# Ordering and widening the GpSimd filler memsets between the indirect gathers of a GNN layer kernel

A Trainium2 kernel in raw Bass, reviewed for correctness before it was run.

## The reference

~~~python
import numpy as np
import jax
import jax.numpy as jnp
def _softmax(x, axis=-1):
    return jax.nn.softmax(x, axis=axis)
def _gelu(x):
    return jax.nn.gelu(x, approximate=True)
def _silu(x):
    return jax.nn.silu(x)
def _sigmoid(x):
    return jax.nn.sigmoid(x)
def _layernorm(x, axis=-1, eps=1e-05):
    m = jnp.mean(x, axis=axis, keepdims=True)
    v = jnp.var(x, axis=axis, keepdims=True)
    return (x - m) / jnp.sqrt(v + eps)
def _scatter_add(tgt, idx, src, axis=0):
    return tgt.at[idx].add(src)
def _segment_sum(src, seg, n):
    return jax.ops.segment_sum(src, seg, n)
kernel_name = 'mk_gnn_preln_d1_gnn_r8_57709c'
def setup_inputs(seed: int=0):
    np.random.seed(seed)
    _w = jnp.asarray
    def _rec_inputs():
        import jax
        import jax.numpy as jnp
        _gk = jax.random.key(seed)
        x = -0.0003713 + 1 * jax.random.normal(jax.random.fold_in(_gk, 1), (12500, 128), jnp.float32)
        src = jax.random.randint(jax.random.fold_in(_gk, 2), (200000,), 0, 12500, jnp.int32)
        dst = jax.random.randint(jax.random.fold_in(_gk, 3), (200000,), 0, 12500, jnp.int32)
        _o = jnp.argsort(dst, stable=True)
        src = src[_o]
        dst = dst[_o]
        return (x, src, dst)
    x, src, dst = _rec_inputs()
    def _L0_gnn_setup():
        import jax, jax.numpy as jnp
        import numpy as np
        N, E, D, H = (12500, 75000, 128, 512)
        key = jax.random.key(seed)
        ks = jax.random.split(key, 9)
        s = 0.05
        return {'z': jax.random.normal(ks[0], (N, D), dtype=jnp.float32), 'edge_index': jax.random.randint(ks[1], (2, E), 0, N, dtype=jnp.int64), 'Wg': jax.random.normal(ks[2], (D, D), dtype=jnp.float32) * s, 'Ws': jax.random.normal(ks[3], (D, D), dtype=jnp.float32) * s, 'bg': jnp.zeros((D,), dtype=jnp.float32), 'W1': jax.random.normal(ks[4], (D, H), dtype=jnp.float32) * s, 'b1': jnp.zeros((H,), dtype=jnp.float32), 'W2': jax.random.normal(ks[5], (H, H), dtype=jnp.float32) * s, 'b2': jnp.zeros((H,), dtype=jnp.float32), 'W3': jax.random.normal(ks[6], (H, D), dtype=jnp.float32) * s, 'b3': jnp.zeros((D,), dtype=jnp.float32)}
    _L0_gnn_all = _L0_gnn_setup()
    _L0_gnn_in = {k: v for k, v in _L0_gnn_all.items() if k in ('Wg', 'Ws', 'bg', 'W1', 'b1', 'W2', 'b2', 'W3', 'b3')}
    del _L0_gnn_all
    return {'x': x, 'src': src, 'dst': dst, 'L0_gnn_Wg': _L0_gnn_in['Wg'], 'L0_gnn_Ws': _L0_gnn_in['Ws'], 'L0_gnn_bg': _L0_gnn_in['bg'], 'L0_gnn_W1': _L0_gnn_in['W1'], 'L0_gnn_b1': _L0_gnn_in['b1'], 'L0_gnn_W2': _L0_gnn_in['W2'], 'L0_gnn_b2': _L0_gnn_in['b2'], 'L0_gnn_W3': _L0_gnn_in['W3'], 'L0_gnn_b3': _L0_gnn_in['b3']}
def reference(x, src, dst, L0_gnn_Wg, L0_gnn_Ws, L0_gnn_bg, L0_gnn_W1, L0_gnn_b1, L0_gnn_W2, L0_gnn_b2, L0_gnn_W3, L0_gnn_b3):
    import jax
    import jax.numpy as jnp
    def _L0_gnn_ref(z, edge_index, Wg, Ws, bg, W1, b1, W2, b2, W3, b3):
        import jax, jax.numpy as jnp
        import numpy as np
        N, E, D, H = (12500, 75000, 128, 512)
        src, dst = (edge_index[0], edge_index[1])
        n = z.shape[0]
        msgs = z[src]
        agg = jax.ops.segment_sum(msgs, dst, num_segments=n)
        deg = jax.ops.segment_sum(jnp.ones((src.shape[0],), z.dtype), dst, num_segments=n)
        agg = agg / jnp.maximum(deg, 1.0)[:, None]
        h = jax.nn.relu(agg @ Wg + z @ Ws + bg)
        h = jnp.tanh(h @ W1 + b1)
        h = jnp.tanh(h @ W2 + b2)
        return h @ W3 + b3
    edge_index = jnp.stack([src, dst])
    h = jnp.maximum(_layernorm(x, axis=-1), 0.0)
    x = x + _L0_gnn_ref(h, edge_index, L0_gnn_Wg, L0_gnn_Ws, L0_gnn_bg, L0_gnn_W1, L0_gnn_b1, L0_gnn_W2, L0_gnn_b2, L0_gnn_W3, L0_gnn_b3)
    return x
_drawn_inputs = setup_inputs
def setup_inputs(seed=0):
    import zlib
    import numpy as np
    out = dict(_drawn_inputs(seed))
    spreads = {'L0_gnn_bg': (0.0, 0.1),
     'L0_gnn_b1': (0.0, 0.1),
     'L0_gnn_b2': (0.0, 0.1),
     'L0_gnn_b3': (0.0, 0.1)}
    factors = {}
    for name, (base, spread) in spreads.items():
        noise = np.random.default_rng([zlib.crc32(name.encode()), seed]).standard_normal(out[name].shape)
        drawn = base * np.exp(spread * noise) if base else spread * noise
        out[name] = jnp.asarray(drawn.astype(out[name].dtype))
    for name, factor in factors.items():
        out[name] = (out[name] * factor).astype(out[name].dtype)
    return out
~~~

## The kernel before

This version failed with a data race:

~~~text
RaceCondition: Single-core race (core 0)
WRITE(breath) without proper synchronization with prior op WRITE(breath) which is Pool instruction #52, but this WRITE is only synchronized with Pool instructions through #50.
Prior Instruction I-614 :  PL Memset out=[dt.float32@breath_set:[[128, 128], [1, 128]]] mode=Const constant=0 
Current Instruction I-618 :  PL Memset out=[dt.float32@breath_set:[[128, 128], [1, 128]]] mode=Const constant=0 
~~~

Parts that the change does not touch are left out, as marked.

~~~python
from contextlib import ExitStack
import numpy as np
import concourse.bass as bass
from concourse import mybir
ALU = mybir.AluOpType
ACT = mybir.ActivationFunctionType
AX = mybir.AxisListType
F32 = mybir.dt.float32
F16 = mybir.dt.float16
I32 = mybir.dt.int32
P = 128
TP = 127
ROWS = 22
ROWS_OF = 98
LAST_OF = 54
POOL_ROWS = 8
GT = 8
RG = 8
RING = RG * GT
RW = 258
LOT = 1
FIRST_LOTS = 12
BLK = 256
SUB = 128
W = 18
REACH = 22
PB = 24
EXTRA_BEHIND = ()
TH = 18
UT = 2 * TH
UCH = 2
CT = TH // UCH
CQ = TH // 4
COUNTED = [*range(CQ), *range(2 * CQ, TH // 2)]
HALF = P // 2
PIECE = 6
WIDEST = 7
WSLOTS = 4
FIRST_UC = 100
PAIRS_BETWEEN = (1, 1, 2, 1, 2, 2, 1, 2, 1, 1, 2, 1, 2, 1, 1, 2)
PAIRS_ALONE = (2, 2, 2, 2, 2, 2, 2, 2, 2, 2, 2, 1, 0, 0, 0, 0)
AHEAD = 18
CARRY_SLOT = 6
TURN_SLOT = 13
CARRY_ALONE = 3
ARENA = 29320
SCALE = 1024.0
FAR = 32.0
EPS = 1e-5
def at(eng, sem, value):
    if not isinstance(value, int) or value > 0:
        eng.wait_ge(sem, value)
def wait_alone(eng, sem, value, passed):
    eng.wait_ge(sem, value)
    eng.sem_inc(passed)
def gnn_program(nc, x, src, dst, Wg, Ws, bg, W1, b1, W2, b2, W3, b3, out):
    N, D = x.shape
    E = src.shape[0]
    H = W1.shape[1]
    HC = H // P
    NT = BLK // P
    TILES = -(-E // P)
    BLOCKS = -(-N // BLK)
    SUBS = BLOCKS * NT
    UNITS = BLOCKS - PB
    STEPS = PB * NT
    GROUPS = 2 * STEPS + 1
    LOTS = GROUPS * GT // LOT
    LOTS_HELD = RING // LOT
    STEP_LOTS = 2 * GT // LOT
    TC = -(-ROWS_OF // ROWS)
    SPREAD = ((0, TP // 16 * 16), (TP // 16 * 16, TP))
    IC = -(-TILES // P)
    STRIP = IC * P
    FULLQ = E // STRIP
    ODD = E % STRIP
    TB = -(-IC // 4)
    PAD_FROM = FULLQ // 32 * 32
    OFF = 2 * N
    MEAN_BUFS = 4
    HI = ROWS_OF // 2
    HG = HI + HI % 2
    PAIRS = -(-HI // 2)
    NP = 2 * WSLOTS
    PIECES = [(p * PIECE, (p + 1) * PIECE if p < NP - 1 else HI) for p in range(NP)]
    UT0 = PB * BLK * E // (N * P) - 20
    UC = IC * P - UT0
    assert D == P and UNITS - 2 + len(EXTRA_BEHIND) == PB - 1 and 1 < (EXTRA_BEHIND or (3,))[0] and (EXTRA_BEHIND or (3,))[-1] < UNITS - 1
    assert TP * ROWS_OF + LAST_OF == N and ODD and TC >= 5 and 2 * HI <= P and ROWS_OF % 2 == 0 and ROWS % 2 == 0 and TP == P - 1
    assert max(hi - lo for lo, hi in PIECES) == WIDEST and PAIRS == 2 + sum(PAIRS_BETWEEN) == 2 + sum(PAIRS_ALONE) and len(PAIRS_BETWEEN) == HC * HC
    assert RG == 8 and TILES > 3 * 512 and TILES - 512 * 3 <= 512
    assert 8 * GROUPS - W == 16 * (STEPS - 1) - 16 + REACH
    def window_first(s):
        return 16 * s - 16
    def is_unit(m):
        return m >= PB
    PERIODS, EXTRA, ORDER, pool = [((), [])], {}, [], 0
    for n in range(1, UNITS):
        if n == 1:
            PERIODS.append(((0, 1), [PB]))
        else:
            PERIODS.append(((2 * pool + 2, 2 * pool + 3), [pool, PB + n - 1]))
            pool += 1
        ORDER += PERIODS[n][1]
        if n in EXTRA_BEHIND:
            EXTRA[n] = ((2 * pool + 2, 2 * pool + 3), pool)
            ORDER.append(pool)
            pool += 1
    LAST_UNIT, LAST_POOL = len(ORDER), len(ORDER) + 1
    ORDER += [BLOCKS - 1, PB - 1]
    PLACE = {m: k for k, m in enumerate(ORDER)}
    assert sorted(ORDER) == list(range(BLOCKS))
    with ExitStack() as ctx:
        def sb(name, shape, dt):
            return ctx.enter_context(nc.sbuf_tensor(name, shape, dt))
        def sem(name):
            return ctx.enter_context(nc.semaphore(name))
        table = nc.dram_tensor("h_table", (BLOCKS * BLK, 2 * D), F16, kind="Internal").ap()
        codes_dram = nc.dram_tensor("unit_codes", (HI, P), F16, kind="Internal").ap()
        wg = sb("wg", [P, D], F32)
        ws = sb("ws", [P, D], F32)
        w1 = sb("w1", [P, H], F32)
        w2 = sb("w2", [P, HC, H], F32)
        w3 = sb("w3", [P, HC, D], F32)
        bgc = sb("bgc", [P, 1], F32)
        b1c = sb("b1c", [P, HC], F32)
        b2c = sb("b2c", [P, HC], F32)
        b3_rows = sb("b3_rows", [P, D], F32)
        ident = sb("ident", [P, P], F32)
        ident16 = sb("ident16", [P, P], F16)
        ones32 = sb("ones32", [1, P], F32)
        ones16 = sb("ones16", [P, P], F16)
        ones_col = sb("ones_col", [P, 1], F32)
        threshold = sb("threshold", [P, 1], F32)
        base_tab = sb("base_tab", [P, SUBS], F32)
        iota16 = sb("iota16", [P, P], F16)
        node16 = sb("node16", [P, BLK], F16)
        code_ptr = sb("code_ptr", [P, 2], F32)
        before16 = sb("before16", [P, P], F16)
        eps = sb("eps", [P, 1], F32)
        breath = sb("breath", [P, P], F32)
        primed = sb("primed", [P, 1], F32)
        dense = sb("dense", [P, (2 * HC + 3) * BLK + NT * D], F32)
        ring = sb("ring", [P, RING * RW], F16)
        ring_tiles = ring[:].rearrange("p (t w) -> p t w", w=RW)
        STAGED = 2 * IC * P
        stage = ring[:, 0:2 * STAGED].bitcast(I32).rearrange("p (k c e) -> p k c e", k=2, c=IC)
        stage_rows = ring[:, 0:2 * STAGED].bitcast(I32).rearrange("p (k e) -> p k e", k=2)
        stagef = ring[:, RING * RW - 2 * STAGED:].bitcast(F32).rearrange("p (k c e) -> p k c e", k=2, c=IC)
        idx_all = sb("idx_all", [P, IC * P], I32)
        dst_all = sb("dst_all", [P, IC * P], F32)
        idx_by_chunk = idx_all[:].rearrange("p (q c) -> p c q", c=IC)
        dst_by_chunk = dst_all[:].rearrange("p (q c) -> p c q", c=IC)
        begun = sb("begun", [P, 1], F32)
        reach_row = dense[0:1, 2 * GT * P:2 * GT * P + SUBS]
        first_row = dense[0:1, 2 * GT * P + SUBS:2 * GT * P + 2 * SUBS]
        lead_row = sb("lead_row", [1, SUBS], I32)
        unit_reach = dense[0:1, 2 * GT * P + 2 * SUBS:2 * GT * P + 2 * SUBS + NT * UNITS]
        unit_row = sb("unit_row", [1, NT * UNITS], I32)
        general_idx = sb("general_idx", [P, 1], I32)
        counts = sb("counts", [P, SUBS], F32)
        total = sb("total", [P, 1], F32)
        weight = sb("weight", [P, 2], F32)
        sub_share = sb("sub_share", [P, 2], F32)
        high_part = sb("high_part", [P, 2, D], F32)
        unit_weight = sb("unit_weight", [P, NT], F32)
        unit_share = sb("unit_share", [P, NT], F32)
        unit_high = high_part
        mean_rows = sb("mean_rows", [P, MEAN_BUFS + NT, D], F32)
        group_all = sb("group_all", [P, UC], F16)
        code_all = sb("code_all", [P, UC], F16)
        inside = sb("inside", [P, UT], F32)
        outside = sb("outside", [P, UT], F32)
        earlier_sum = outside
        group16 = sb("group16", [P, 2 * UT], F16)
        carry16 = sb("carry16", [P, NT, HG], F16)
        q_sb = sb("q_sb", [P, P], F32)
        qlT = sb("qlT", [P, P], F16)
        general = sb("general", [1, 1], I32)
        xin = sb("xin", [P, ROWS_OF, D], F32)
        tab = xin[:].bitcast(F16)
        arena = sb("arena", [P, ARENA], F16)
        A_LB = HI * RW
        A_COUNT = A_LB + UT * HG
        A_EARLIER = A_COUNT + UT // 2 * HG
        A_PAY = A_EARLIER + NT * TH * TH
        A_OHR = A_PAY + 2 * UT * HI
        A_W = A_OHR + 2 * NT * CT * HALF
        unit_msgs = arena[:, 0:A_LB].rearrange("p (g w) -> p g w", w=RW)
        codes = arena[:, A_W - HI * P:A_W]
        hits = arena[:, A_LB:A_COUNT].rearrange("p (t g) -> p t g", g=HG)
        hits_by_half = arena[:, A_LB:A_COUNT].rearrange("p (h t g) -> p h t g", h=NT, g=HG)
        hits_by_count = arena[:, A_LB:A_COUNT].rearrange("p (h s x) -> p h s x", h=NT, s=2)
        counted = arena[:, A_COUNT:A_EARLIER].rearrange("p (h x) -> p h x", h=NT)
        group_count = arena[:, A_COUNT:A_EARLIER].rearrange("p (h t g) -> p h t g", h=NT, g=HG)
        earlier = arena[:, A_EARLIER:A_PAY].rearrange("p (h d t) -> p h d t", h=NT, t=TH)
        earlier_by_sum = arena[:, A_EARLIER:A_PAY].rearrange("p (h s x) -> p h s x", h=NT, s=2)
        oh_pay = arena[:, A_PAY:A_OHR].rearrange("p (t k g) -> p t k g", k=2, g=HI)
        group_rows = group16[:].rearrange("p (h k t) -> p h k t", h=NT, k=2)
        group_of = group_rows[:, :, 1]
        group_before = bass.AP(tensor=group_of.tensor, offset=0, ap=[group_of.ap[0], [2 * TH, NT], [1, TH], [1, TH]])
        oh_rank = arena[:, A_OHR:A_W].rearrange("p (b h t w) -> p b h t w", b=2, h=NT, t=CT)
        wide = arena[:, A_W:A_W + WSLOTS * WIDEST * BLK].rearrange("p (s g d) -> p s g d", s=WSLOTS, d=BLK)
        wide_l = arena[:, A_W:A_W + WSLOTS * WIDEST * BLK].rearrange("p (s g j w) -> p s g j w", s=WSLOTS, g=WIDEST, j=2)
        assert A_EARLIER <= A_W - HI * P and A_PAY <= A_W - HI * P + PIECE * P and A_OHR <= A_W - HI * P + 6 * PIECE * P
        assert A_OHR + NT * CT * HALF <= A_W - HI * P + PIECES[6][1] * P
        assert HG % 2 == 0 and TH % 2 == 0 and A_W + WSLOTS * WIDEST * BLK <= ARENA
        hval = arena[:, 4 * ROWS * 13:4 * ROWS * 13 + 4 * ROWS * (D + 2)].bitcast(F32).rearrange("p (s r d) -> p s r d", s=2, r=ROWS)
        SPLIT = 2 * max(FIRST_UC, UC - FIRST_UC)
        split = [arena[:, k * SPLIT:(k + 1) * SPLIT].bitcast(I32) for k in range(6)]
        split_first = [arena[:, A_PAY + 2 * k * FIRST_UC:A_PAY + 2 * (k + 1) * FIRST_UC].bitcast(I32) for k in range(6)]
        assert 6 * SPLIT <= A_LB and FIRST_UC < UC and 4 * ROWS * (13 + D + 2) <= A_LB and 12 * FIRST_UC <= A_OHR - A_PAY
        norm = arena[:, 0:4 * ROWS * 13].bitcast(F32)
        stats = norm[:, 0:12 * ROWS].rearrange("p (s r k) -> p s r k", s=2, k=6)
        pair_sums = norm[:, 12 * ROWS:16 * ROWS].rearrange("p (s r k) -> p s r k", s=2, k=2)
        apart, variance = (norm[:, k * ROWS:(k + 2) * ROWS].rearrange("p (s r) -> p s r", s=2) for k in (16, 18))
        sdev, scale, shift = (norm[:, k * ROWS:(k + 2) * ROWS].rearrange("p (s r) -> p s r", s=2) for k in (20, 22, 24))
        onehot = sb("onehot", [P, 2, W, P], F16)
        mask = onehot[:].rearrange("p b j w -> p (b j w)")[:, 0:TILES]
        own_pair = sb("own_pair", [P, 3, 2, BLK], F16)
        hown_odd = sb("hown_odd", [P, BLK], F32)
        xblk = sb("xblk", [P, 3, NT, D], F32)
        SLOTS = 3
        h2T = dense[:, 0:HC * BLK].rearrange("p (c n) -> p c n", c=HC)
        h3T = dense[:, HC * BLK:2 * HC * BLK].rearrange("p (c n) -> p c n", c=HC)
        hownT, meanT, h1T = (dense[:, (2 * HC + k) * BLK:(2 * HC + k + 1) * BLK] for k in range(3))
        count = arena[:, 0:2 * BLK].bitcast(F32)
        share = arena[:, 2 * BLK:4 * BLK].bitcast(F32)
        gen_tblk = arena[:, 4 * BLK:4 * BLK + NT * 2 * D].rearrange("p (t d) -> p t d", t=NT)
        hown = [hownT, hown_odd[:]]
        iota = dense[:, 0:BLK]
        oblk = dense[:, (2 * HC + 3) * BLK:].rearrange("p (t d) -> p t d", t=NT)
        banks = ctx.enter_context(nc.psum_tensor("banks", [P, 8, 512], F32))
        flat_ps = banks[:].rearrange("p b c -> p (b c)")
        seg_ps = [banks[:, b, :] for b in range(2)]
        main_ps = seg_ps[0]
        own_ps = banks[:, 3, 0:BLK]
        mean_ps = banks[:, 3, BLK:2 * BLK]
        out_ps = banks[:, 2, 0:BLK].rearrange("p (t d) -> p t d", t=NT)
        l1_ps = banks[:, 3, 0:BLK]
        l2_ps = [banks[:, 4 + c // 2, (c % 2) * BLK:(c % 2 + 1) * BLK] for c in range(HC)]
        l3_ps = [banks[:, 4 + c % 2, (c // 2) * BLK:(c // 2 + 1) * BLK] for c in range(HC)]
        unit_ps = [banks[:, 6 + b, :] for b in range(2)]
        place_ps = banks[:, 1, 0:3 * UT].rearrange("p (k t) -> p k t", k=3)
        rank_ps = banks[:, 1, 3 * UT:4 * UT]
        iota_ps = banks[:, 1, 6 * UT + 2 * W:6 * UT + 2 * W + HG]
        qd_ps = banks[:, 1, 6 * UT + 2 * W + HG:6 * UT + 2 * W + HG + HI]
        rank_by_half = rank_ps.rearrange("p (h t) -> p h t", h=NT)
        rel_ps = banks[:, 1, 6 * UT:6 * UT + 2 * W].rearrange("p (b j) -> p b j", b=2)
        carry_ps = banks[:, 2, 512 - NT * HG:512].rearrange("p (h g) -> p h g", h=NT)
        q_ps = banks[:, 7, 0:2 * HI]
        qT_ps = banks[:, 7, P:2 * P]
        turn_ps = [banks[:, b, :] for b in (6, 7, 0, 1, 2, 3, 4, 5)]
        first_ps = flat_ps[:, 2 * 512:2 * 512 + TILES]
        begun_ps = banks[0:1, 6, 0:P]
        verdict_ps = banks[0:1, 7, 0:1]
        gen_sum_ps = banks[:, 0, 0:BLK]
        gen_count_ps = banks[:, 1, 0:BLK]
        weights_in = sem("weights_in")
        src_in = sem("src_in")
        dst_in = sem("dst_in")
        stage_padded = sem("stage_padded")
        tail_zero = sem("tail_zero")
        stage_cast = sem("stage_cast")
        ident_zero = sem("ident_zero")
        ident_ready = sem("ident_ready")
        iota_ready = sem("iota_ready")
        consts_ready = sem("consts_ready")
        turned = sem("turned")
        idx_turned = sem("idx_turned")
        dst_turned = sem("dst_turned")
        first_spread = sem("first_spread")
        mask_ready = sem("mask_ready")
        begun_ready = sem("begun_ready")
        begun_turned = sem("begun_turned")
        reach_ready = sem("reach_ready")
        lead_ready = sem("lead_ready")
        total_ready = sem("total_ready")
        verdict_turned = sem("verdict_turned")
        general_ready = sem("general_ready")
        x_in = [sem(f"x_in{s}") for s in range(TC)]
        stats_done = sem("stats_done")
        spread_done = sem("spread_done")
        moments_done = sem("moments_done")
        sdev_ready = sem("sdev_ready")
        scale_done = sem("scale_done")
        shift_ready = sem("shift_ready")
        scaled = sem("scaled")
        pool_scaled = sem("pool_scaled")
        high_ready = sem("high_ready")
        pair_ready = sem("pair_ready")
        table_in = [sem(f"table_in{s}") for s in range(2)]
        issuing = sem("issuing")
        dve_passed = sem("dve_passed")
        gathered = [sem(f"gathered{s}") for s in range(RG)]
        rel_held = sem("rel_held")
        base_made = sem("base_made")
        split_done = sem("split_done")
        codes_split = sem("codes_split")
        unit_placed = sem("unit_placed")
        hits_ready = sem("hits_ready")
        group_count_ready = sem("group_count_ready")
        carry_done = sem("carry_done")
        carry_taken = sem("carry_taken")
        oh_pay_ready = sem("oh_pay_ready")
        earlier_ready = sem("earlier_ready")
        picked_ready = sem("picked_ready")
        rank_ready = sem("rank_ready")
        oh_rank_ready = sem("oh_rank_ready")
        q_done = sem("q_done")
        q_ready = sem("q_ready")
        qd_held = sem("qd_held")
        qT_done = sem("qT_done")
        qlT_ready = sem("qlT_ready")
        codes_out = sem("codes_out")
        codes_in = sem("codes_in")
        wide_ready = sem("wide_ready")
        pair_done = sem("pair_done")
        pair_taken = sem("pair_taken")
        sum_done = sem("sum_done")
        unit_weight_ready = sem("unit_weight_ready")
        unit_share_ready = sem("unit_share_ready")
        unit_high_ready = sem("unit_high_ready")
        unit_mean_done = sem("unit_mean_done")
        onehot_ready = sem("onehot_ready")
        seg_done = sem("seg_done")
        weight_ready = sem("weight_ready")
        sub_share_ready = sem("sub_share_ready")
        high_part_ready = sem("high_part_ready")
        mean_done = sem("mean_done")
        own_in = [sem(f"own_in{s}") for s in range(3)]
        pad_in = sem("pad_in")
        own_added = sem("own_added")
        xblk_in = [sem(f"xblk_in{s}") for s in range(3)]
        gen_tblk_in = sem("gen_tblk_in")
        gen_xblk_in = sem("gen_xblk_in")
        pre_turned = sem("pre_turned")
        pre_ready = sem("pre_ready")
        count_ready = sem("count_ready")
        share_ready = sem("share_ready")
        gen_mean_ready = sem("gen_mean_ready")
        l1_done = sem("l1_done")
        h1_ready = sem("h1_ready")
        l2_done = sem("l2_done")
        h2_ready = sem("h2_ready")
        l3_done = sem("l3_done")
        h3_ready = sem("h3_ready")
        l4_done = sem("l4_done")
        biased = sem("biased")
        oblk_ready = sem("oblk_ready")
        out_in = sem("out_in")
        gen_idx_ready = sem("gen_idx_ready")
        gen_gathered = sem("gen_gathered")
        gen_counting = sem("gen_counting")
        pe_passed = sem("pe_passed")
        gen_onehot = sem("gen_onehot")
        gen_seg = sem("gen_seg")
        gen_moved = sem("gen_moved")
        gen_raised = sem("gen_raised")
        x_rows = x[0:TP * ROWS_OF, :].rearrange("(p s) d -> p s d", s=ROWS_OF)
        x_last = x[TP * ROWS_OF:N, :].rearrange("(p s) d -> p s d", p=1)
        t_rows = table[0:TP * ROWS_OF, :].rearrange("(p s) d -> p s d", s=ROWS_OF)
        t_last = table[TP * ROWS_OF:N, :].rearrange("(p s) d -> p s d", p=1)
        def ring_column(slot):
            if isinstance(slot, int):
                return ring[:, slot * RW:slot * RW + 2 * D + 1]
            return ring[:, bass.ds(slot * RW, 2 * D + 1)]
        def window_slot(q, lead, j):
            if q == 0:
                return j
            first = window_first(q) % RING + j
            if first + REACH < RING:
                return lead + first
            if first >= RING:
                return lead + (first - RING)
            return (lead + first) & (RING - 1)
        def chunk_rows(c):
            rows = min(ROWS, ROWS_OF - c * ROWS)
            return P, rows, xin[:, c * ROWS:c * ROWS + rows]
        def chunk_parts(c):
            first, end = c * ROWS, min((c + 1) * ROWS, ROWS_OF)
            parts = [(lo, hi, first, end) for lo, hi in SPREAD]
            return parts + [(TP, P, first, min(end, LAST_OF))] if first < LAST_OF else parts
        def chunk_of(whole, last, lo, hi, first, end):
            return last[:, first:end] if lo == TP else whole[lo:hi, first:end]
        def row_of(g, j):
            return 2 * g + j
        def table_whole(eng):
            for s in range(2):
                eng.wait_ge(table_in[s], 16 * sum(len(chunk_parts(c)) for c in range(s, TC, 2)))
        def over_blocks(eng, step):
            step(0, 0)
            with eng.Fori(1, BLOCKS - 1) as m:
                step(m, m)
# ... lines 395 to 424 left out
        def _(sp):
# ... lines 426 to 460 left out
                return buf if n == BLK else buf[0:n, t]
            def load_own(m, slot):
                for half in range(2):
                    sp.dma_start(own_pair[:, slot, half], table[m * BLK:(m + 1) * BLK, half * D:(half + 1) * D], transpose=True
                                 ).then_inc(own_in[slot], 16)
            def load_table(m):
                for t, n, inc in parts_of(m):
                    sp.dma_start(held(gen_tblk, t, n), rows(table, m, t, n)).then_inc(gen_tblk_in, inc)
            def load_x(m, slot, xsem):
                for t, n, inc in parts_of(m):
                    sp.dma_start(held(xblk[:, slot], t, n), rows(x, m, t, n)).then_inc(xsem, inc)
            def store_block(m, k):
                sp.wait_ge(oblk_ready, k + 1)
                for t, n, inc in parts_of(m):
                    sp.dma_start(rows(out, m, t, n), held(oblk, t, n)).then_inc(out_in, inc)
            def load_first(m, slot):
                load_own(m, slot)
                load_x(m, slot, xblk_in[slot])
            def store_and_load(m, k, slot, following):
                if following is not None:
                    sp.wait_ge(own_added, k + 1)
                    load_own(following, slot)
                store_block(m, k)
                if following is not None:
                    load_x(following, slot, xblk_in[slot])
            def spread_codes(n):
                sp.wait_ge(qlT_ready, n + 1)
                sp.dma_start(codes_dram, qlT[0:HI]).then_inc(codes_out, 16)
                sp.wait_ge(codes_out, 16 * (n + 1))
                sp.dma_start(codes, codes_dram.rearrange("(o g) w -> o (g w)", o=1).partition_broadcast(P)
                             ).then_inc(codes_in, 16)
            def again(m, k):
                sp.wait_ge(oblk_ready, k)
                load_table(m)
                load_x(m, 0, gen_xblk_in)
                store_block(m, k)
            table_whole(sp)
            sp.wait_ge(pad_in, 16)
            def finish_block(k):
                slot, _use = slot_use(k)
                store_and_load(ORDER[k], k, slot, ORDER[k + SLOTS] if k + SLOTS < BLOCKS else None)
            for k in range(SLOTS):
                load_first(ORDER[k], k)
            spread_codes(0)
            spread_codes(1)
            for n, (_steps, blocks) in list(enumerate(PERIODS))[1:]:
                if n < UNITS - 1:
                    spread_codes(n + 1)
                for m in blocks:
                    finish_block(PLACE[m])
                if n in EXTRA:
                    finish_block(PLACE[EXTRA[n][1]])
            finish_block(LAST_UNIT)
            finish_block(LAST_POOL)
            repeat = is_general(sp)
            sp.wait_ge(out_in, 16 * NT * BLOCKS)
            with sp.If(repeat):
                again_over_blocks(sp, again)
                sp.wait_ge(out_in, 2 * 16 * NT * BLOCKS)
        @block.gpsimd
        def _(pool):
            nc.gpsimd.memset(ident[:], 0.0).then_inc(ident_zero, 1)
            pool.wait_ge(ident_zero, 1)
            nc.gpsimd.affine_select(out=ident[:], in_=ident[:], compare_op=ALU.not_equal, fill=1.0, base=0,
                                    pattern=[[-1, P]], channel_multiplier=1).then_inc(ident_ready, 1)
            nc.gpsimd.iota(iota, pattern=[[1, BLK]], base=0, channel_multiplier=0,
                           allow_small_or_imprecise_dtypes=True).then_inc(iota_ready, 1)
            pool.wait_ge(ident_ready, 1)
            nc.gpsimd.tensor_copy(ident16[:], ident[:]).then_inc(ident_ready, 1)
            nc.gpsimd.iota(threshold[:], pattern=[[0, 1]], base=0, channel_multiplier=SUB,
                           allow_small_or_imprecise_dtypes=True).then_inc(iota_ready, 1)
            nc.gpsimd.iota(base_tab[:, 0:STEPS], pattern=[[SUB, STEPS]], base=0, channel_multiplier=0,
                           allow_small_or_imprecise_dtypes=True).then_inc(iota_ready, 1)
            nc.gpsimd.iota(base_tab[:, STEPS:SUBS], pattern=[[SUB, SUBS - STEPS]], base=STEPS * SUB - 1, channel_multiplier=0,
                           allow_small_or_imprecise_dtypes=True).then_inc(iota_ready, 1)
            nc.gpsimd.iota(first_row, pattern=[[16, SUBS]], base=-15, channel_multiplier=0,
                           allow_small_or_imprecise_dtypes=True).then_inc(iota_ready, 1)
            pool.wait_ge(iota_ready, 5)
            pool.wait_ge(ident_ready, 2)
            nc.gpsimd.memset(xin[P - 32:P, LAST_OF:ROWS_OF], 0.0).then_inc(tail_zero, 1)
            pool.wait_ge(tail_zero, 1)
            for c in range(TC):
                s = c % 2
                p, rows, held = chunk_rows(c)
                at(pool, pair_ready, c - 1)
                pool.wait_ge(shift_ready, c + 1)
                for r in range(min(POOL_ROWS, rows // 2 - 1)):
                    ins = nc.gpsimd.tensor_scalar(hval[0:p, s, r, 0:D], held[0:p, r], scale[0:p, s, r:r + 1],
                                                  shift[0:p, s, r:r + 1], ALU.mult, ALU.add)
                ins.then_inc(pool_scaled, 1)
            table_whole(pool)
            pool.wait_ge(turned, 2 * TB)
            pool.wait_ge(idx_turned, TB)
            def gather_lot(d):
                for t in range(LOT * d, LOT * (d + 1)):
                    k = t // GT % RG
                    nc.gpsimd.indirect_dma_start(
                        out=ring_tiles[:, t % RING, 0:2 * D], out_offset=None, in_=table,
                        in_offset=bass.IndirectOffsetOnAxis(ap=idx_all[:, t:t + 1], axis=0),
                    ).then_inc(gathered[k], 16)
                    nc.gpsimd.memset(breath[:], 0.0)
            for d in range(LOTS):
                if d == FIRST_LOTS:
                    pool.wait_ge(qlT_ready, 1)
                elif d >= LOTS_HELD and d % STEP_LOTS == 0:
                    wait_alone(pool, mean_done, (d - LOTS_HELD) // STEP_LOTS + 2, issuing)
                gather_lot(d)
            with pool.If(is_general(pool)):
                def gather_tile(t, n):
                    wait_alone(pool, gen_idx_ready, n, issuing)
                    nc.gpsimd.indirect_dma_start(
                        out=ring_tiles[:, 0, 0:2 * D], out_offset=None, in_=table,
                        in_offset=bass.IndirectOffsetOnAxis(ap=general_idx[:, 0:1], axis=0),
                    ).then_inc(gen_gathered, 16)
                with pool.Fori(0, BLOCKS) as m:
                    pool.sem_inc(gen_counting)
                    over_all_tiles(pool, m, gather_tile)
                    wait_alone(pool, gen_seg, (m + 1) * TILES, issuing)
                    pool.inc_swdge_sem([gen_gathered], [16 * TILES], mode="sub")
        @block.tensor
        def _(pe):
            pe.wait_ge(ident_ready, 1)
            for b in (*range(TB, 2 * TB), *range(TB)):
                k, c0 = b // TB, b % TB * 4
                pe.wait_ge(stage_cast, 2 - k)
                for c in range(c0, min(c0 + 4, IC)):
                    mm = nc.tensor.transpose(turn_ps[b][:, (c - c0) * P:(c - c0 + 1) * P],
                                             stagef[:, k, c, :], ident[:])
                mm.then_inc(turned, 1)
            pe.wait_ge(dst_turned, TB)
            pe.wait_ge(consts_ready, 1)
            for c0 in range(0, TILES, 512):
                n = min(512, TILES - c0)
                mm = nc.tensor.matmul(first_ps[:, c0:c0 + n], ones32[:], dst_all[0:1, c0:c0 + n], start=True, stop=True)
            mm.then_inc(first_spread, 1)
            pe.wait_ge(begun_ready, 1)
            pe.wait_ge(idx_turned, 1)
            nc.tensor.matmul(begun_ps, begun[:], ident[:], start=True, stop=True).then_inc(begun_turned, 1)
            def begin_sums(s):
                at(pe, mean_done, s)
                for g in range(2 * s + 1 if s else 0, 2 * s + 3):
                    pe.wait_ge(gathered[g % RG], 16 * GT * (g // RG + 1))
                pe.wait_ge(onehot_ready, s + 1)
                if s == 0:
                    return None
                return pe.value_load(lead_row[0:1, s:s + 1], min_val=0, max_val=REACH)
            def sum_tiles(s, lead, tiles):
                for j in tiles:
                    mm = nc.tensor.matmul(main_ps[:, 0:2 * D + 1], onehot[:, s % 2, j, :],
                                          ring_column(window_slot(s, lead, j)), start=(j == 0), stop=(j == W - 1))
                    if j == W - 1:
                        mm.then_inc(seg_done, 1)
            def segment(s):
                sum_tiles(s, begin_sums(s), range(W))
            def turn_own():
                for t in range(NT):
                    for half in range(2):
                        mm = nc.tensor.matmul(own_ps[:, t * P:(t + 1) * P], gen_tblk[:, t, half * D:(half + 1) * D],
                                              ident16[:], start=(half == 0), stop=(half == 1))
                return mm
            def turn_rows(k, means, mean_count, buf):
                at(pe, pre_ready, k)
                pe.wait_ge(means, mean_count)
                for t in range(NT):
                    mm = nc.tensor.transpose(mean_ps[:, t * P:(t + 1) * P], mean_rows[:, buf + t, :], ident[:])
                mm.then_inc(pre_turned, 1)
            def turn(k):
                turn_rows(k, *mean_of(ORDER[k]))
            def carry_groups(n):
                pe.wait_ge(group_count_ready, 2 * (n + 1))
                at(pe, oblk_ready, PLACE[PERIODS[n - 1][1][0]] if n > 1 else 0)
                for t in COUNTED:
                    mm = nc.tensor.matmul(carry_ps, before16[:], group_count[:, :, t], start=(t == COUNTED[0]),
                                          stop=(t == COUNTED[-1]))
                mm.then_inc(carry_done, 1)
            def place_chunk(n, c):
                if c == 0:
                    at(pe, pair_taken, PAIRS * n)
                pe.wait_ge(oh_rank_ready, UCH * n + c + 1)
                for t in range(CT):
                    for h in range(NT):
                        mm = nc.tensor.matmul(q_ps[h * HALF:(h + 1) * HALF], oh_rank[:, c % 2, h, t],
                                              oh_pay[:, h * TH + c * CT + t].rearrange("p k g -> p (k g)"),
                                              start=(c == 0 and t == 0), stop=(c == UCH - 1 and t == CT - 1))
                mm.then_inc(q_done, 1)
            def turn_codes(n):
                pe.wait_ge(q_ready, n + 1)
                nc.tensor.transpose(qT_ps, q_sb[:], ident[:]).then_inc(qT_done, 1)
            def gather_pairs(n, pairs):
                for pr in pairs:
                    if pr == 0:
                        at(pe, unit_mean_done, NT * n)
                        at(pe, qlT_ready, n + 1)
                    for g in range(2 * pr, min(2 * pr + 2, HI)):
                        for p, (lo, hi) in enumerate(PIECES):
                            if g == lo:
                                pe.wait_ge(wide_ready, 2 * NP * n + p + 1)
                            if lo <= g < hi:
                                piece, k = p, g - lo
                        if g % 2 == 0 and g >= 4:
                            pe.wait_ge(pair_taken, PAIRS * n + g // 2 - 1)
# ... lines 662 to 1513 left out
_INS = ['x', 'src', 'dst', 'L0_gnn_Wg', 'L0_gnn_Ws', 'L0_gnn_bg', 'L0_gnn_W1', 'L0_gnn_b1',
        'L0_gnn_W2', 'L0_gnn_b2', 'L0_gnn_W3', 'L0_gnn_b3']
def kernel(**inputs):
# ... lines 1517 to 1520 left out
    for name in _INS:
        a = np.ascontiguousarray(inputs[name])
        arrays[f"in_{name}_dram"] = a
        args.append(nc.dram_tensor(f"in_{name}_dram", a.shape, mybir.dt.from_np(a.dtype), kind="ExternalInput").ap())
    args.append(nc.dram_tensor("out_0_dram", tuple(inputs['x'].shape), F32, kind="ExternalOutput").ap())
# ... lines 1526 to 1529 left out
~~~

## The change

Pool issues one indirect gather per 128-edge tile and follows each with a memset of a scratch tile, `breath`, which spaces out the gathers. Consecutive memsets wrote the same bytes with nothing ordering them. A new semaphore, `breathed`, counts finished memsets, and each memset now waits for all earlier ones. The scratch tile is also doubled to 256 fp32 columns, which lengthens each pause.

~~~diff
--- before.py
+++ after.py
@@ -137,9 +137,9 @@
         node16 = sb("node16", [P, BLK], F16)
         code_ptr = sb("code_ptr", [P, 2], F32)
         before16 = sb("before16", [P, P], F16)
         eps = sb("eps", [P, 1], F32)
-        breath = sb("breath", [P, P], F32)
+        breath = sb("breath", [P, 2 * P], F32)
         primed = sb("primed", [P, 1], F32)
         dense = sb("dense", [P, (2 * HC + 3) * BLK + NT * D], F32)
         ring = sb("ring", [P, RING * RW], F16)
         ring_tiles = ring[:].rearrange("p (t w) -> p t w", w=RW)
@@ -290,8 +290,9 @@
         high_ready = sem("high_ready")
         pair_ready = sem("pair_ready")
         table_in = [sem(f"table_in{s}") for s in range(2)]
         issuing = sem("issuing")
+        breathed = sem("breathed")
         dve_passed = sem("dve_passed")
         gathered = [sem(f"gathered{s}") for s in range(RG)]
         rel_held = sem("rel_held")
         base_made = sem("base_made")
@@ -557,9 +558,11 @@
                     nc.gpsimd.indirect_dma_start(
                         out=ring_tiles[:, t % RING, 0:2 * D], out_offset=None, in_=table,
                         in_offset=bass.IndirectOffsetOnAxis(ap=idx_all[:, t:t + 1], axis=0),
                     ).then_inc(gathered[k], 16)
-                    nc.gpsimd.memset(breath[:], 0.0)
+                    if t:
+                        pool.wait_ge(breathed, t)
+                    nc.gpsimd.memset(breath[:], 0.0).then_inc(breathed, 1)
             for d in range(LOTS):
                 if d == FIRST_LOTS:
                     pool.wait_ge(qlT_ready, 1)
                 elif d >= LOTS_HELD and d % STEP_LOTS == 0:
~~~

## The check

The check is the build for the chip, then a run in the instruction-level simulator with its race detector on. The run must end, and the outputs must be finite and agree with the reference within bounds. The ways it can end:

A. it passes
B. a data race: two accesses to the same memory (SBUF, PSUM or DRAM) that nothing orders, a PSUM bank conflict among them
C. a semaphore race: a wait that different increments can meet, or an increment or clear that is not ordered with a wait and can change what the wait sees
D. deadlock or hang: instructions wait on each other for ever, whether the build finds the cycle, the simulator stops, or the run times out
E. NaN or inf turns up in an output or on the way
F. wrong values: finite, but they differ from the reference by more than the check allows
G. a read of memory that was never written or still holds another tile's data, or an access out of bounds
H. the build refuses the kernel: no space, an operand or instruction that the hardware rules do not allow, or a check of the builder such as low-precision accumulation
I. the chip stops the program with an error

## The review, before the run

**Order of the `breath` writes.** Pool is the only visible writer of `breath`, and no visible line reads it. The earlier report was Pool write against Pool write, with synchronisation reaching only Pool instruction #50 while the prior memset was #52. Now each memset carries `.then_inc(breathed, 1)`, and every memset but the first is preceded by `pool.wait_ge(breathed, t)`. Memset 1 waits for 1, which only memset 0 can supply. Memset t waits for t, which needs all of memsets 0 to t-1. The write-write pair is closed on every trip.

**Counts.** PB = 24 and NT = 2 give STEPS = 48 and GROUPS = 97. With GT = 8 and LOT = 1, LOTS = 776. `range(LOT * d, LOT * (d + 1))` yields t = d, so t runs over 0..775 once each, without gaps. Before memset t exactly t increments have been issued, so the wait can be met and is exact. `if t:` skips only t = 0. The loop is unrolled Python, so no trip resets or repeats a count. The peak of 776 is below the 1664 that `gathered[0]` reaches.

**Semaphore race.** All visible increments of `breathed` come from one engine, each is ordered behind the previous one by the wait, and nothing visible clears it. No wait can be met by a different set of increments. Roughly 115 semaphores are declared, under the 256 on the core, of which some are reserved.

**Deadlock.** The new wait depends only on earlier Pool memsets, which depend on nothing later. The stalls on `qlT_ready` at d = 12 and on `mean_done` at d >= 64 are unchanged and come before the gather of that trip. The memset does not delay the completion of a gather already issued.

**Placement of the wait.** It sits between the gather and the memset, so it guards the memset. The waits in front of the gathers are the old ones, including `wait_alone(pool, mean_done, ...)`, which guards ring slot reuse.

**Ring and `gathered`.** Slot `t % RING`, semaphore `t // GT % RG` and the 16 per gather are untouched. PE still waits for `16 * GT * (g // RG + 1)`.

**SBUF space.** This place deserves the least trust. `breath` grows from 512 to 1024 bytes per partition in a nearly full SBUF. Among the large items, in bytes, are:
- arena 58640, xin 50176, ring 33024, dense 12288
- onehot 9216, w2 8192, idx_all and dst_all 6656 each
- own_pair, xblk and mean_rows 3072 each
- group_all and code_all 1832 each (UC = 916)

With every other tensor the total is 211876. Rounding each tensor up to 32 bytes adds 636, giving 212512. The Trainium skill's page on SBUF puts the usable size at about 208 KiB, which leaves a few hundred bytes. That fits, but a coarser rounding or constants reserved by the library could consume it. With 64-byte rounding the total would be 213312, which would not fit. The 32-byte rounding is the likelier one.

**Operands.** The memset is fp32 into SBUF, 128 partitions by 256 columns, starting at partition 0. GpSimd may write it, and no PSUM is involved. A full-tile write cannot go out of bounds.

**Numerics.** `breath` feeds nothing visible, so outputs do not depend on its width or on the pause. Longer pauses hold the shared GpSimd/Vector port for longer, which changes timing only.

**Faults hidden behind the earlier one.** The earlier run stopped at the second memset, so the later segment sums, units and stores were not exercised in it. Their visible waits are count-based and not altered here. This leaves a small residue for a second race or a wrong value.

Chances: A 0.80, B 0.05, C 0.02, D 0.02, E 0.01, F 0.02, G 0.01, H 0.06, I 0.01.

Forecast: A

## The result

The version passed the check.

## Why

The earlier run decides what had to change. It stopped on two memsets of `breath` by the same engine: the later one "is only synchronized with Pool instructions through #50", while the prior one "is Pool instruction #52". Program order on Pool did not count as ordering. Both writes put zeros in the same bytes, and the detector still refused them.

**Memset against memset.** Each memset now ends in `.then_inc(breathed, 1)`, and `pool.wait_ge(breathed, t)` stands in front of memset t. LOT is 1, so trip d issues exactly tile t = d, and t runs from 0 to 775. When Pool reaches the wait of trip t, exactly t increments have been issued, by memsets 0 to t-1. All of them must have finished for the wait to pass. One write at a time is then in flight on `breath`, and each wait can be met by only one set of increments.

Small slips around this line would have broken it (none was run):
- With `t - 1`, memset t could start while one earlier memset was unfinished, which is the old race.
- With `t + 1`, memset 1 would wait for 2. Only memset 0 stands before that wait in code order, and the second increment belongs to memset 1 itself, which stands after it. Pool would wait for ever.
- With `t % RING` in the wait, the value asked for at t = 64 would be 0, which is already reached, and at t = 65 the value 1 would long have been reached. The order would be lost from the second lap of the ring.

**The gathers.** The wait stands after the gather of its own trip, and the gathers keep their old guards. At d = 64, `wait_alone(pool, mean_done, (d - LOTS_HELD) // STEP_LOTS + 2, issuing)` asks for 2. Tiles 64 to 79 overwrite slots 0 to 15. Step 2 begins reading at tile 16, so the slots are free once steps 0 and 1 are done.

The eight `gathered` semaphores are shared by groups eight apart. Group 8 is issued only after that `mean_done` wait. If `mean_done` counts one per step, PE has by then passed its waits for groups 0 to 4, so group 8 cannot fill group 0's count.

**Deadlock.** The new wait depends only on Pool memsets that stand earlier in code and depend on nothing later. It adds no edge from Pool to another engine.

**Space.** Doubling `breath` costs 512 bytes per partition. By the review's sum, 212512 bytes of about 208 KiB are taken. The build accepted the kernel, so it fits.

**What is not settled.** The two parts of the change were not run apart. The semaphore alone accounts for the removed race, since a wider tile orders nothing. Whether the wider memset is needed is not shown, and neither is the allocator's exact rounding. Waits in the parts left out rest on the pass, not on a reading.

## On a chip

The memset exists to space the gathers in time, and the pass says nothing about whether 256 columns give the wanted spacing on a chip. The Trainium skill's page on the GPSIMD engine says that it shares its SBUF interfaces with VectorE, so how these longer writes and the descriptor generation fit beside Vector work is open; nothing shown measures it.

## The review in hindsight

The forecast was right. The deciding step was the count: "Before memset t exactly t increments have been issued, so the wait can be met and is exact." It rests on t taking each value from 0 to 775 once and in order, and it closes the race, the semaphore race and the hang together.

The review also worked out the SBUF sum in place of assuming that 512 more bytes would fit, and it named the thin margin of a few hundred bytes as the place of least trust. The build bore out that the kernel fits.

One statement came without its ground: "The earlier run stopped at the second memset". The report gives I-614, I-618, #52 and #50, and the review did not connect any of these with a trip of the loop. The code supplies a ground: nothing visible between memsets 0 and 1 could order them, so the first pair was already unordered. The forecast did not depend on it.

## What to carry to other kernels

Off TensorE, two writes of the same bytes by one engine can be reported as a race even when both write the same constant, so a scratch write repeated in a loop there needs something that orders each write behind the one before, such as a completion count and a wait. When such a wait is added on a semaphore that only these writes of the same bytes raise, work out how many increments have been issued in code order before it on each trip: the wait should ask for exactly that number, and the number must not restart while the semaphore keeps its count. When the same change enlarges a buffer, add up the SBUF bytes per partition again.
